# A change to a kernel

A Trainium2 kernel in Tile for eight cores. Each change is traced through the code before it is run; then its result is given, and at the end why.

## The reference

~~~python
import numpy as np
import jax
import jax.numpy as jnp
def _softmax(x, axis=-1):
    return jax.nn.softmax(x, axis=axis)
def _gelu(x):
    return jax.nn.gelu(x, approximate=True)
def _silu(x):
    return jax.nn.silu(x)
def _sigmoid(x):
    return jax.nn.sigmoid(x)
def _layernorm(x, axis=-1, eps=1e-05):
    m = jnp.mean(x, axis=axis, keepdims=True)
    v = jnp.var(x, axis=axis, keepdims=True)
    return (x - m) / jnp.sqrt(v + eps)
def _scatter_add(tgt, idx, src, axis=0):
    return tgt.at[idx].add(src)
def _segment_sum(src, seg, n):
    return jax.ops.segment_sum(src, seg, n)
kernel_name = 'mk_flamingo_gated_d1_seqx_r4_7792cc'
def setup_float32(seed: int=0):
    np.random.seed(seed)
    _w = jnp.asarray
    def _rec_inputs():
        import jax
        import jax.numpy as jnp
        _rk = jax.random.key(0)
        x = -0.0003929 + 0.9999 * jax.random.normal(jax.random.fold_in(_rk, 1), (16, 128, 1024), jnp.float32)
        _lenS = 128 - jax.random.randint(jax.random.fold_in(_rk, 7), (16,), 0, max(1, 128 // 4) + 1, jnp.int32)
        _lenS2 = 128 - jax.random.randint(jax.random.fold_in(_rk, 8), (16,), 0, max(1, 128 // 4) + 1, jnp.int32)
        _ctx_4096P = jax.random.normal(jax.random.fold_in(_rk, 11), (16, 16, 1024), jnp.float32)
        _ctx_4096c = jax.random.dirichlet(jax.random.fold_in(_rk, 511), 0.3 * jnp.ones((16,), jnp.float32), (16, 128))
        _ctx_4096t = jnp.einsum('bsk,bkd->bsd', _ctx_4096c, _ctx_4096P)
        _ctx_4096t = _ctx_4096t * jax.lax.rsqrt(jnp.mean(jnp.square(_ctx_4096t)) + 1e-12) * 0.953939
        ctx_4096 = 2.81802e-05 + 1.00001 * (_ctx_4096t + 0.3 * jax.random.normal(jax.random.fold_in(_rk, 611), (16, 128, 1024), jnp.float32))
        _g = jax.random.normal(jax.random.fold_in(_rk, 9001), (2, 1), jnp.float32)
        _g = jnp.sign(_g) * jnp.maximum(jnp.abs(_g), 1.0) + (_g == 0) * 1.0
        g_xattn = _g[0]
        g_ffn = _g[1]
        return (x, ctx_4096, g_xattn, g_ffn)
    x, ctx_4096, g_xattn, g_ffn = _rec_inputs()
    def _L0_xattn_setup():
        import jax, jax.numpy as jnp
        import numpy as np
        EMBED = 1024
        HEADS = 32
        GROUP = 4
        KV_HEADS = HEADS // GROUP
        HEAD_DIM = EMBED // HEADS
        B, S = (2, 512)
        key = jax.random.key(0)
        ks = jax.random.split(key, 7)
        scale = 0.02
        return {'queries': jax.random.normal(ks[0], (B, S, EMBED), dtype=jnp.float32), 'keys': jax.random.normal(ks[1], (B, S, EMBED), dtype=jnp.float32), 'values': jax.random.normal(ks[2], (B, S, EMBED), dtype=jnp.float32), 'Wq': jax.random.normal(ks[3], (EMBED, EMBED), dtype=jnp.float32) * scale, 'Wk': jax.random.normal(ks[4], (EMBED, KV_HEADS * HEAD_DIM), dtype=jnp.float32) * scale, 'Wv': jax.random.normal(ks[5], (EMBED, KV_HEADS * HEAD_DIM), dtype=jnp.float32) * scale, 'Wo': jax.random.normal(ks[6], (EMBED, EMBED), dtype=jnp.float32) * scale}
    _L0_xattn_all = _L0_xattn_setup()
    _L0_xattn_in = {k: v for k, v in _L0_xattn_all.items() if k in ('Wq', 'Wk', 'Wv', 'Wo')}
    del _L0_xattn_all
    def _L0_ffn_setup():
        import jax, jax.numpy as jnp
        import numpy as np
        D = 1024
        F = 2752
        B, S = (4, 512)
        key = jax.random.key(0)
        k_x, k_g, k_u, k_d = jax.random.split(key, 4)
        scale = 0.02
        return {'x': jax.random.normal(k_x, (B, S, D), dtype=jnp.float32), 'W_gate': jax.random.normal(k_g, (F, D), dtype=jnp.float32) * scale, 'W_up': jax.random.normal(k_u, (F, D), dtype=jnp.float32) * scale, 'W_down': jax.random.normal(k_d, (D, F), dtype=jnp.float32) * scale}
    _L0_ffn_all = _L0_ffn_setup()
    _L0_ffn_in = {k: v for k, v in _L0_ffn_all.items() if k in ('W_gate', 'W_up', 'W_down')}
    del _L0_ffn_all
    return {'x': x, 'ctx_4096': ctx_4096, 'g_xattn': g_xattn, 'g_ffn': g_ffn, 'L0_xattn_Wq': _L0_xattn_in['Wq'], 'L0_xattn_Wk': _L0_xattn_in['Wk'], 'L0_xattn_Wv': _L0_xattn_in['Wv'], 'L0_xattn_Wo': _L0_xattn_in['Wo'], 'L0_ffn_W_gate': _L0_ffn_in['W_gate'], 'L0_ffn_W_up': _L0_ffn_in['W_up'], 'L0_ffn_W_down': _L0_ffn_in['W_down']}
def reference_float32(x, ctx_4096, g_xattn, g_ffn, L0_xattn_Wq, L0_xattn_Wk, L0_xattn_Wv, L0_xattn_Wo, L0_ffn_W_gate, L0_ffn_W_up, L0_ffn_W_down):
    import jax
    import jax.numpy as jnp
    def _L0_xattn_ref(queries, keys, values, Wq, Wk, Wv, Wo):
        import jax, jax.numpy as jnp
        import numpy as np
        EMBED = 1024
        HEADS = 32
        GROUP = 4
        KV_HEADS = HEADS // GROUP
        HEAD_DIM = EMBED // HEADS
        B, S = (2, 512)
        b, s, _ = queries.shape
        q = (queries @ Wq).reshape(b, s, KV_HEADS, GROUP, HEAD_DIM)
        k = (keys @ Wk).reshape(b, s, KV_HEADS, HEAD_DIM)
        v = (values @ Wv).reshape(b, s, KV_HEADS, HEAD_DIM)
        scale = 1.0 / jnp.sqrt(jnp.asarray(HEAD_DIM, dtype=q.dtype))
        scores = jnp.einsum('bqhgd,bkhd->bhgqk', q, k) * scale
        attn = jax.nn.softmax(scores, axis=-1)
        out = jnp.einsum('bhgqk,bkhd->bqhgd', attn, v)
        out = out.reshape(b, s, EMBED)
        return out @ Wo
    def _L0_ffn_ref(x, W_gate, W_up, W_down):
        import jax, jax.numpy as jnp
        import numpy as np
        D = 1024
        F = 2752
        B, S = (4, 512)
        out_shape = x.shape[:-1] + (W_down.shape[0],)
        xt = x.reshape(-1, x.shape[-1])
        up = xt @ W_up.T
        gate = jax.nn.silu(xt @ W_gate.T)
        y = gate * up @ W_down.T
        return y.reshape(out_shape)
    x = x + jnp.tanh(g_xattn[0]) * _L0_xattn_ref(_layernorm(x, axis=-1), ctx_4096, ctx_4096, L0_xattn_Wq, L0_xattn_Wk, L0_xattn_Wv, L0_xattn_Wo)
    x = x + jnp.tanh(g_ffn[0]) * _L0_ffn_ref(_layernorm(x, axis=-1), L0_ffn_W_gate, L0_ffn_W_up, L0_ffn_W_down)
    return x
_drawn_inputs = setup_float32
def setup_float32(seed=0):
    import zlib
    import numpy as np
    out = dict(_drawn_inputs(seed))
    spreads = {}
    factors = {}
    for name, (base, spread) in spreads.items():
        noise = np.random.default_rng([zlib.crc32(name.encode()), seed]).standard_normal(out[name].shape)
        drawn = base * np.exp(spread * noise) if base else spread * noise
        out[name] = jnp.asarray(drawn.astype(out[name].dtype))
    for name, factor in factors.items():
        out[name] = (out[name] * factor).astype(out[name].dtype)
    return out
def setup_inputs():
    return {k: jnp.asarray(v).astype(jnp.bfloat16) for k, v in setup_float32(0).items()}
def reference(**inputs):
    out = reference_float32(**{k: v.astype(jnp.float32) for k, v in inputs.items()})
    return jax.tree.map(lambda v: v.astype(jnp.bfloat16), out)
~~~

## The kernel

This version passes the check below.

~~~python
from contextlib import ExitStack
from concourse import bass, mybir
from concourse.libnrt import (
    PhysicalAddress,
    get_dma_mask_from_physical,
    logical_to_physical_core_id,
)
BF = mybir.dt.bfloat16
F32 = mybir.dt.float32
AF = mybir.ActivationFunctionType
ALU = mybir.AluOpType
AX = mybir.AxisListType
ET = mybir.EngineType
GROUPS = [list(range(8))]
ALL8 = ("core_a", "core_b", "hbm")
PIECES = [768, 768, 640, 576]
PIECE_P = [128, 128, 128, 96]
N_ARMS = 512
EPS = 1e-5
LAST = [(0, 0, [512]), (0, 512, [512]), (1, 0, [512]), (1, 512, [256]), (1, 768, [128, 128])]
def input_shard_spec():
    return {
        "x": (ALL8, None, None),
        "ctx_4096": (ALL8, None, None),
        "L0_ffn_W_gate": (None, ALL8),
        "L0_ffn_W_up": (None, ALL8),
        "L0_ffn_W_down": (ALL8, None),
    }
def kernel(tc, ins, outs):
    nc = tc.nc
    x, ctx = ins["x"], ins["ctx_4096"]
    wq, wk, wv, wo = (ins["L0_xattn_W" + c] for c in "qkvo")
    wg, wu, wd = (ins["L0_ffn_W_" + c] for c in ("gate", "up", "down"))
    out = outs[0]
    with (
        tc.sbuf_pool(name="big", bufs=1) as big,
        tc.sbuf_pool(name="small", bufs=1) as small,
        tc.sbuf_pool(name="rot", bufs=2) as rot,
        ExitStack() as stack,
    ):
        body(tc, nc, stack, big, small, rot, x, ctx, wq, wk, wv, wo, wg, wu, wd,
             ins["g_xattn"], ins["g_ffn"], out)
def body(tc, nc, stack, big, small, rot, x, ctx, wq, wk, wv, wo, wg, wu, wd, g1, g2, out):
    pe, dve, act, pool, sp = nc.tensor, nc.vector, nc.scalar, nc.gpsimd, nc.sync
    def at(shape, off, name, dt=BF):
        return big.tile(shape, dt, name=name, offset=off)
    OW = [0, 24576, 49152, 69632]
    ctx_s = at([128, 2, 1024], 69632, "ctx_s")
    ctxT = at([128, 8, 256], 73728, "ctxT")
    xn = at([128, 2, 1024], 77824, "xn")
    xnT = at([128, 8, 256], 81920, "xnT")
    wk_s = at([128, 8, 256], 88064, "wk_s")
    wv_s = at([128, 8, 256], 92160, "wv_s")
    wq_r = at([128, 8, 1024], 49152, "wq_r")
    wq_s = at([128, 8, 2, 4, 4, 32], 96256, "wq_s")
    wo_s = at([128, 8, 1024], 112640, "wo_s")
    on = 135168
    ngu = []
    for i, w in enumerate(PIECES):
        r = w // PIECE_P[i]
        ngu.append(at([PIECE_P[i], 2, r, 128], on, f"ngu{i}"))
        on += 2 * r * 256
    nd = at([128, 2752], 146944, "nd")
    os_ = 152448
    sgu = []
    for i, w in enumerate(PIECES):
        sgu.append(at([128, 2, w], os_, f"sgu{i}"))
        os_ += 4 * w
    sd = [at([128, 11, 128], 163456 + i * 2816, f"sd{i}") for i in range(2)]
    x_s = at([128, 2, 1024], 169088, "x_s")
    qT = at([128, 2, 2, 4, 128], 173184, "qT")
    kT = at([128, 2, 256], 177280, "kT")
    V = at([128, 2, 8, 34], 178304, "V")
    x1 = at([128, 2, 1024], 187648, "x1", F32)
    act.preload_act_table_set("natural_log_exp_and_others")
    gb = small.tile([128, 2], BF, name="gb")
    act.dma_start(out=gb[:, 0:1], in_=g1[None, :].to_broadcast([128, 1]))
    act.dma_start(out=gb[:, 1:2], in_=g2[None, :].to_broadcast([128, 1]))
    for b in range(2):
        sp.dma_start(out=x_s[:, b, :], in_=x[b])
    for b in range(2):
        sp.dma_start(out=ctx_s[:, b, :], in_=ctx[b])
    sp.dma_start(out=wk_s[:], in_=wk[:, :].rearrange("(k p) n -> p k n", p=128))
    wqv = wq[:, :].rearrange("(k p) n -> p k n", p=128)
    for i, ks in ((0, slice(0, 4)), (0, slice(4, 8)), (1, slice(0, 8))):
        sp.dma_start(out=wq_r[:, ks, i * 512:(i + 1) * 512], in_=wqv[:, ks, i * 512:(i + 1) * 512])
    sp.dma_start(out=wv_s[:], in_=wv[:, :].rearrange("(k p) n -> p k n", p=128))
    def load_share(i):
        f0, w = sum(PIECES[:i]), PIECES[i]
        for j, src in enumerate((wg, wu)):
            sp.dma_start(
                out=ngu[i][:, j, :, :],
                in_=src[f0:f0 + w, :].rearrange("(p r) d -> p r d", p=PIECE_P[i]),
            )
    load_share(0)
    load_share(1)
    sp.dma_start(out=wo_s[:], in_=wo[:, :].rearrange("(k p) n -> p k n", p=128))
    load_share(2)
    load_share(3)
    sp.dma_start(out=nd[:], in_=wd[:, :])
    ident = small.tile([128, 128], BF, name="ident")
    pool.memset(ident[:], 0.0)
    pool.affine_select(out=ident[:], in_=ident[:], compare_op=ALU.not_equal, fill=1.0,
                       base=0, pattern=[[-1, 128]], channel_multiplier=1)
    eps = small.tile([128, 1], F32, name="eps")
    dve.memset(eps[:], EPS)
    dve.memset(V[:, :, :, 32:33], 1.0)
    mbuf = [small.tile([128, 4, 32], BF, name=f"mbuf{u}") for u in range(8)]
    for u in range(8):
        (pool if u > 1 else dve).memset(mbuf[u][:], 0.0)
    N = {}
    def stats(src, b, i, tag):
        if i == 0:
            N["st", tag, b] = rot.tile([128, 2, 6], F32, name="st" + tag)
        dve.bn_stats(out=N["st", tag, b][:, i, :], in_=src[:, b, i * 512:(i + 1) * 512])
    def rstd(b, tag):
        mv = N["mv", tag, b] = rot.tile([128, 2], F32, name="mv" + tag)
        dve.bn_aggr(out=mv[:], in_=N["st", tag, b][:].rearrange("p a c -> p (a c)"))
        rs = N["rs", tag, b] = rot.tile([128, 1], F32, name="rs" + tag)
        act.activation(out=rs[:], in_=mv[:, 1:2], func=AF.Ln, bias=eps[:])
        act.activation(out=rs[:], in_=rs[:], func=AF.Exp, scale=-0.5)
    def apply(src, dst, b, tag):
        dve.tensor_scalar(out=dst[:, b, :], in0=src[:, b, :], scalar1=N["mv", tag, b][:, 0:1],
                          scalar2=N["rs", tag, b][:], op0=ALU.subtract, op1=ALU.mult)
    def half_transposed(src, dst, b, c, copy):
        t = pt([128, 4, 128], BF)
        for k in range(4):
            pe.transpose(t[:, k, :], src[:, b, (4 * c + k) * 128:(4 * c + k + 1) * 128], ident[:])
        copy(out=dst[:, 4 * c:4 * c + 4, b * 128:(b + 1) * 128], in_=t[:])
    def transposed(src, dst, b, copies=(dve.tensor_copy, act.copy)):
        for c, copy in enumerate(copies):
            half_transposed(src, dst, b, c, copy)
    attn = at([128, 2, 1024], 199936, "attn")
    attnT = at([128, 8, 256], 92160, "attnT")
    x2n = at([128, 2, 1024], 88064, "x2n")
    x2nT = at([128, 8, 256], 195840, "x2nT")
    tg = small.tile([128, 2], F32, name="tg")
    WGU = [at([128, 8, 2, w], OW[i], f"WGU{i}") for i, w in enumerate(PIECES)]
    WD = [at([128, 8, 11, 128], (88064, 112640)[i], f"WD{i}") for i in range(2)]
    pp = stack.enter_context(tc.psum_pool(name="pp", bufs=3))
    pw = stack.enter_context(tc.psum_pool(name="pw", bufs=1))
    def pt(shape, dt=F32):
        return pp.tile(shape, dt, name="p")
    idle = small.tile([128, 512], BF, name="idle")
    dve.memset(idle[:], 0.0)
    def warm(n, t=None):
        t = t or pt([128, 512])
        for _ in range(n):
            pe.matmul(t[:], lhsT=idle[:, 0:128], rhs=idle[:], start=True, stop=True)
    with tc.manual_schedule(engines={ET.PE, ET.DVE, ET.Activation}):
        warm(8)
        sel = small.tile([128, 4, 128], BF, name="sel")
        sel1 = small.tile([128, 4], F32, name="sel1")
        dve.tensor_reduce(out=sel1[:], in_=ident[:].rearrange("p (h r) -> p r h", h=4)[:, 0:4, :],
                          axis=AX.X, op=ALU.add)
        dve.tensor_copy(out=sel[:], in_=sel1[:].unsqueeze(2).to_broadcast([128, 4, 128]))
        def k_proj(hq):
            t = pt([128, 256])
            for k in range(8):
                pe.matmul(t[:], lhsT=wk_s[:, k, hq * 128:(hq + 1) * 128], rhs=ctxT[:, k, :],
                          start=k == 0, stop=k == 7)
            act.copy(out=kT[:, hq, :], in_=t[:])
        def v_proj(b):
            t = pt([128, 256])
            for k in range(8):
                pe.matmul(t[:], lhsT=ctxT[:, k, b * 128:(b + 1) * 128], rhs=wv_s[:, k, :],
                          start=k == 0, stop=k == 7)
            act.copy(out=V[:, b, :, 0:32], in_=t[:].rearrange("p (h d) -> p h d", d=32))
        for b in range(2):
            stats(x_s, b, 0, "a")
            stats(x_s, b, 1, "a")
            if b:
                transposed(ctx_s, ctxT, 0)
            rstd(b, "a")
        apply(x_s, xn, 0, "a")
        transposed(ctx_s, ctxT, 1)
        apply(x_s, xn, 1, "a")
        transposed(xn, xnT, 0)
        k_proj(0)
        transposed(xn, xnT, 1)
        k_proj(1)
        def q_permute(hq, ks):
            src = wq_r[:, ks, hq * 512:(hq + 1) * 512].rearrange(
                "p k (h g d) -> p k h g d", h=4, g=4)
            for g in range(4):
                (dve if g < 2 else pool).tensor_copy(
                    out=wq_s[:, ks, hq, g, :, :], in_=src[:, :, :, g, :])
        def q_proj(hq, g):
            t = pt([128, 256])
            for k in range(8):
                pe.matmul(t[:], lhsT=wq_s[:, k, hq, g, :, :].rearrange("p h d -> p (h d)"),
                          rhs=xnT[:, k, :], start=k == 0, stop=k == 7)
                if k == 3:
                    yield
            (act.copy if g % 2 else dve.tensor_copy)(
                out=qT[:, hq, :, g, :], in_=t[:].rearrange("p (b q) -> p b q", b=2))
            yield
        def spread(gu=None, d=()):
            t, w = pt([128, 1024], BF), 0
            if gu:
                i, j = gu
                w, P = PIECES[i], PIECE_P[i]
                r = w // P
                for q in range(r):
                    pe.transpose(t[:, q * P:(q + 1) * P], ngu[i][:, j, q, :], ident[:P, :P])
            for n, q in enumerate(d):
                c = q * 128 if q < 21 else 2624
                pe.transpose(t[:, w + n * 128:w + (n + 1) * 128], nd[:, c:c + 128], ident[:])
            yield
            if gu:
                act.copy(out=sgu[i][:, j, :].rearrange("d (p r) -> d r p", r=r),
                         in_=t[:, 0:w].rearrange("d (r p) -> d r p", r=r))
            for half in range(2):
                part = [q for q in d if q // 11 == half]
                if part:
                    at0 = w + 128 * d.index(part[0])
                    (act.copy if gu else dve.tensor_copy)(
                        out=sd[half][:, part[0] % 11:part[-1] % 11 + 1, :],
                        in_=t[:, at0:at0 + 128 * len(part)].rearrange("p (n c) -> p n c", c=128))
            yield
        def send(pairs):
            views = [(d[:].rearrange("p r j w -> p r (j w)"), s_[:].rearrange("p j w -> p (j w)"))
                     for d, s_ in pairs]
            with tc.collective(replica_groups=GROUPS, shared_outs=[d for d, _ in views],
                               sems=len(views)) as cc:
                incs = [cc.remote_dma_broadcast_einops(d, s_, remote_sem=cc.sems[n],
                                                       repeat="R p c -> S p R c")
                        for n, (d, s_) in enumerate(views)]
                for n, (d, _) in enumerate(views):
                    cc.wait_inc(cc.sems[n], incs[n], acquire=[d])
        with tc.psum_pool(name="ps", bufs=2) as ps:
            U = {}
            def parts(u):
                b, hq, p = u // 4, u // 2 % 2, u % 2
                hs = [2 * p, 2 * p + 1]
                return b, hq, p, hs, [slice(32 * h, 32 * h + 32) for h in hs]
            def A(u):
                b, hq, p, hs, prs = parts(u)
                s = ps.tile([128, 2, 512], F32, name="s")
                for g in range(4):
                    for i, pr in enumerate(prs):
                        pe.matmul(s[:, i, g * 128:(g + 1) * 128], lhsT=qT[pr, hq, b, g, :],
                                  rhs=kT[pr, hq, b * 128:(b + 1) * 128],
                                  start=True, stop=True, tile_position=(pr.start, 0))
                dve.tensor_reduce(out=mbuf[u][:, hs[0]:hs[0] + 2, 0:4],
                                  in_=s[:].rearrange("p h (g k) -> p h g k", g=4),
                                  axis=AX.X, op=ALU.max, negate=True)
            def B(u):
                mt = pt([128, 128], BF)
                pe.transpose(mt[:], mbuf[u][:].rearrange("p a c -> p (a c)"), ident[:])
                mT = rot.tile([128, 128], BF, name="mT")
                act.copy(out=mT[:], in_=mt[:])
                U[u, "m"] = mT
            def C(u):
                b, hq, p, hs, prs = parts(u)
                st_ = U[u, "st"] = ps.tile([128, 2, 512], F32, name="s")
                for i, pr in enumerate(prs):
                    pe.matmul(st_[:, i, :], lhsT=kT[pr, hq, b * 128:(b + 1) * 128],
                              rhs=qT[pr, hq, b, :, :].rearrange("p g q -> p (g q)"),
                              start=True, stop=False, tile_position=(pr.start, 0))
            def X(u):
                b, hq, p, hs, prs = parts(u)
                mT, st_ = U[u, "m"], U[u, "st"]
                for g in range(4):
                    for i, pr in enumerate(prs):
                        pe.matmul(st_[:, i, g * 128:(g + 1) * 128], lhsT=sel[pr, g, :],
                                  rhs=mT[pr, :], start=False, stop=g == 3,
                                  tile_position=(pr.start, 0))
                P = at([128, 2, 4, 128], 179392 + 2048 * (u % 4), f"P{u}")
                act.activation(out=P[:].rearrange("p h g q -> p h (g q)"), in_=st_[:],
                               func=AF.Exp, scale=32.0 ** -0.5)
                U[u, "P"] = P
            def O(u):
                if (u, "o") not in U:
                    U[u, "o"] = pt([128, 512])
                return U[u, "o"][:, 0:264].rearrange("p (e d) -> p e d", d=33)
            def H(u):
                O(u)
                warm(1, U[u, "o"])
            def D(u):
                b, hq, p, hs, prs = parts(u)
                P = U[u, "P"]
                o = O(u)
                for e in range(8):
                    pe.matmul(o[:, e, :], lhsT=P[:, e // 4, e % 4, :],
                              rhs=V[:, b, hq * 4 + hs[e // 4], 0:33], start=True, stop=True)
            def E(u):
                b, hq, p, hs, prs = parts(u)
                o = O(u)
                rc = rot.tile([128, 8], F32, name="rc")
                dve.reciprocal(out=rc[:], in_=o[:, :, 32])
                c0 = hq * 512 + p * 256
                dve.tensor_tensor(
                    out=attn[:, b, c0:c0 + 256].rearrange("p (e d) -> p e d", d=32),
                    in0=o[:, :, 0:32], in1=rc[:].unsqueeze(2).to_broadcast([128, 8, 32]),
                    op=ALU.mult)
            def wo_half(b, hf, own=True):
                t = pw.tile([128, 512], F32, name="w") if own else pt([128, 512])
                for k in range(8):
                    pe.matmul(t[:], lhsT=attnT[:, k, b * 128:(b + 1) * 128],
                              rhs=wo_s[:, k, hf * 512:(hf + 1) * 512], start=k == 0, stop=k == 7)
                    if k == 3:
                        yield
                sl = slice(hf * 512, (hf + 1) * 512)
                dve.scalar_tensor_tensor(out=x1[:, b, sl], in0=t[:], scalar=tg[:, 0:1],
                                         in1=x_s[:, b, sl], op0=ALU.mult, op1=ALU.add)
                yield
                stats(x1, b, hf, "b")
                yield
            def run(steps):
                for f in steps:
                    next(f)
            q1 = [q_proj(1, g) for g in range(4)]
            w0 = [wo_half(0, 0), wo_half(0, 1)]
            w1 = [wo_half(1, 0, False), wo_half(1, 1)]
            gu = [spread((i, j)) for i in range(4) for j in range(2)]
            q0 = [q_proj(0, g) for g in range(4)]
            q_permute(0, slice(0, 4))
            run([q0[0], q0[1]])
            q_permute(0, slice(4, 8))
            run([q0[0], q0[1], q0[2], q0[2]])
            gf = small.tile([128, 2], F32, name="gf")
            dve.tensor_scalar(out=gf[:], in0=gb[:], scalar1=20.0, scalar2=-20.0, op0=ALU.min, op1=ALU.max)
            act.activation(out=gf[:], in_=gf[:], func=AF.Exp, scale=2.0)
            dve.tensor_scalar(out=gf[:], in0=gf[:], scalar1=1.0, scalar2=None, op0=ALU.add)
            dve.reciprocal(out=gf[:], in_=gf[:])
            dve.tensor_scalar(out=tg[:], in0=gf[:], scalar1=-2.0, scalar2=1.0, op0=ALU.mult, op1=ALU.add)
            run([q0[3], q0[3]])
            A(0)
            q_permute(1, slice(0, 8))
            run([q1[0], q1[0]])
            B(0)
            C(0)
            A(1)
            run([q1[1], q1[1]])
            X(0)
            run([q1[2], q1[2]])
            B(1)
            C(1)
            run([q1[3], q1[3]])
            v_proj(0)
            fill = {
                1: lambda: run([gu[0], gu[0], gu[1]]),
                2: lambda: v_proj(1),
                3: lambda: (half_transposed(attn, attnT, 0, 0, act.copy), run([gu[2]])),
                4: lambda: run([w0[0]]),
                5: lambda: (half_transposed(attn, attnT, 0, 1, act.copy), run([w0[0]])),
                6: lambda: run([w0[1]]),
                7: lambda: (half_transposed(attn, attnT, 1, 0, act.copy), run([w0[1]])),
            }
            for u in range(1, 8):
                if u < 7:
                    A(u + 1)
                X(u)
                D(u - 1)
                E(u - 1)
                fill[u]()
                if u < 7:
                    B(u + 1)
                    C(u + 1)
                if u == 1:
                    run([gu[1]])
                    send([(WGU[0], sgu[0])])
                if u == 3:
                    run([gu[2]])
            D(7)
            E(7)
            run([w0[0], w0[1], w1[0], gu[3], gu[3]])
            send([(WGU[1], sgu[1])])
            half_transposed(attn, attnT, 1, 1, act.copy)
            rstd(0, "b")
            apply(x1, x2n, 0, "b")
        hT = at([128, 22, 256], 173184, "hT")
        dve.memset(hT[0:64, 21, :], 0.0)
        pf = stack.enter_context(tc.psum_pool(name="pf", bufs=4))
        def gate_up(t, i, q, cols):
            for gu in range(2):
                for k in range(8):
                    pe.matmul(t[:, gu, cols], lhsT=WGU[i][:, k, gu, q * 128:(q + 1) * 128],
                              rhs=x2nT[:, k, cols], start=k == 0, stop=k == 7)
        def swish(t, j):
            gs = rot.tile([128, 256], BF, name="gs", bufs=3)
            act.activation(out=gs[:], in_=t[:, 0, :], func=AF.Silu)
            dve.tensor_tensor(out=hT[:, j, :], in0=gs[:], in1=t[:, 1, :], op=ALU.mult)
        first = [pf.tile([128, 2, 256], F32, name="f") for _ in range(4)]
        run([w1[0], w1[0], w1[1]])
        transposed(x2n, x2nT, 0)
        run([w1[1], w1[1]])
        rstd(1, "b")
        apply(x1, x2n, 1, "b")
        for q in range(4):
            gate_up(first[q], 0, q, slice(0, 128))
        transposed(x2n, x2nT, 1)
        for q in range(4):
            gate_up(first[q], 0, q, slice(128, 256))
            swish(first[q], q)
            run([gu[4 + q], gu[4 + q]])
        send([(WGU[2], sgu[2]), (WGU[3], sgu[3])])
        for i in range(4):
            for q in range(4 if i == 0 else 0, PIECES[i] // 128):
                t = pf.tile([128, 2, 256], F32, name="f")
                gate_up(t, i, q, slice(0, 256))
                swish(t, 6 * i + q if i < 3 else 17 + q)
                if i == 1 and q < 4:
                    run(2 * [spread(None, list(range(6 * q, min(6 * q + 6, 22))))])
                    if q == 3:
                        send([(WD[0], sd[0]), (WD[1], sd[1])])
        WH = at([128, 8, 128], 135168, "WH")
        for gu in range(2):
            dve.tensor_copy(out=WH[:, :, gu * 64:(gu + 1) * 64], in_=WGU[3][:, :, gu, 512:576])
        t = pf.tile([128, 256], F32, name="f")
        for k in range(8):
            pe.matmul(t[:], lhsT=WH[:, k, :], rhs=x2nT[:, k, :], start=k == 0, stop=k == 7)
        gs = rot.tile([128, 256], BF, name="gs", bufs=3)
        act.activation(out=gs[64:128, :], in_=t[0:64, :], func=AF.Silu)
        dve.tensor_tensor(out=hT[64:128, 21, :], in0=gs[64:128, :], in1=t[64:128, :], op=ALU.mult)
    outv = out[:, :, :].rearrange("(r b) p d -> b p r d", b=2)
    off, rv, ys = 0, [], []
    for n, (b, c0, widths) in enumerate(LAST):
        w = sum(widths)
        rv.append(at([128, 8, w], 16 * off, f"rv{n}"))
        ys.append(at([128, w], 169088 + 2 * off, f"y{n}"))
        off += w
    with tc.collective(replica_groups=GROUPS, shared_outs=[r[:] for r in rv],
                       sems=sum(len(ws) for _, _, ws in LAST)) as cc:
        sems = iter(cc.sems)
        for n, (b, c0, widths) in enumerate(LAST):
            lo, used = 0, []
            for w in widths:
                cols = slice(lo, lo + w)
                t = pt([128, w])
                c = c0 + lo
                for j in range(22):
                    pe.matmul(t[:], lhsT=hT[:, j, b * 128:(b + 1) * 128],
                              rhs=WD[j // 11][:, c // 128:(c + w) // 128, j % 11, :],
                              start=j == 0, stop=j == 21)
                dve.scalar_tensor_tensor(out=ys[n][:, cols], in0=t[:], scalar=tg[:, 1:2],
                                         in1=x1[:, b, c:c + w], op0=ALU.mult, op1=ALU.add)
                used.append(next(sems))
                lo += w
                store = outv[b][:, :, c0:c0 + lo] if lo == sum(widths) else None
                gather(tc, nc, cc, used, ys[n], rv[n], cols, store)
def lanes(arm, rank):
    base = arm.logical - arm.logical % 8
    src, to = (logical_to_physical_core_id(base + r, arm.node_id_4, trn_type="TRN2")
               for r in (rank, 0))
    return PhysicalAddress.from_phys(to), get_dma_mask_from_physical(src, to)
def gather(tc, nc, cc, sems, y, rv, cols, store):
    for arm in tc.SwitchCoreId([ET.Pool, ET.SP], n=N_ARMS):
        rank = arm.logical % 8
        if rank:
            pa, mask = lanes(arm, rank)
            cc.remote_dma(rv[:, rank, cols], y[:, cols], remote_sem=sems[-1], pid=pa.pnc,
                          routing_id=pa.rid, dma_engine_mask=mask)
        elif store is not None:
            cc.wait_entry_barrier(synchronizes=[rv[:]])
            nc.sync.dma_start(out=store[:, 0, :], in_=y[:])
            total = sum(lanes(arm, r)[1].bit_count() for r in range(1, 8))
            for sem in sems:
                cc.wait_inc(sem, total, acquire=[rv[:]])
            nc.sync.dma_start(out=store[:, 1:8, :], in_=rv[:, 1:8, :])
~~~

## The check

Each version is built for the chip and then run in the instruction-level simulator with its race detector on. The run must end, and the outputs must be finite and agree with the reference within bounds. A version can fail by a data race, a semaphore race, a deadlock, NaN or inf, wrong values, a read of memory that it has not written, or a refusal by the build. The simulator fills memory that was never written with NaN and refuses most reads of bytes that still belong to an earlier tile. Tile gives a tile its slot at its first write; tiles of one tag take their slots in the order in which the code first writes them, while other ready work may be reordered; a deadlock over slots is found when the kernel is built. The race detector takes semaphore waits and drains, with what follows from them, as order. Queue order serves between TensorE's matmuls and transposes, except in the row-tile case below; on another engine it does not order a compute instruction's write after an earlier compute instruction's read, whatever the distance. It also counts as data races, when nothing orders them, two engines on one PSUM bank and 32-partition quadrant, reads included; two matmuls from different row tiles of one tiling mode into one bank and quadrant; and two Pool instructions in which different Q7 cores both read or both write the same 16 partitions, the cores being counted from each operand's start partition. A wait on an engine's compute instruction covers its earlier compute instructions. Most reads of SBUF or PSUM bytes last written under another tensor's name are refused, padding included.

## Change 1, to the kernel above

~~~diff
--- before.py
+++ after.py
@@ -13,8 +13,8 @@
 ET = mybir.EngineType
 GROUPS = [list(range(8))]
 ALL8 = ("core_a", "core_b", "hbm")
-PIECES = [768, 768, 640, 576]
-PIECE_P = [128, 128, 128, 96]
+FS = 344
+ROWS = [128, 128, 88]
 N_ARMS = 512
 EPS = 1e-5
 LAST = [(0, 0, [512]), (0, 512, [512]), (1, 0, [512]), (1, 512, [256]), (1, 768, [128, 128])]
@@ -22,8 +22,8 @@
     return {
         "x": (ALL8, None, None),
         "ctx_4096": (ALL8, None, None),
-        "L0_ffn_W_gate": (None, ALL8),
-        "L0_ffn_W_up": (None, ALL8),
+        "L0_ffn_W_gate": (ALL8, None),
+        "L0_ffn_W_up": (ALL8, None),
         "L0_ffn_W_down": (ALL8, None),
     }
 def kernel(tc, ins, outs):
@@ -44,7 +44,7 @@
     pe, dve, act, pool, sp = nc.tensor, nc.vector, nc.scalar, nc.gpsimd, nc.sync
     def at(shape, off, name, dt=BF):
         return big.tile(shape, dt, name=name, offset=off)
-    OW = [0, 24576, 49152, 69632]
+    OW = [0, 32768, 65536]
     ctx_s = at([128, 2, 1024], 69632, "ctx_s")
     ctxT = at([128, 8, 256], 73728, "ctxT")
     xn = at([128, 2, 1024], 77824, "xn")
@@ -54,18 +54,10 @@
     wq_r = at([128, 8, 1024], 49152, "wq_r")
     wq_s = at([128, 8, 2, 4, 4, 32], 96256, "wq_s")
     wo_s = at([128, 8, 1024], 112640, "wo_s")
-    on = 135168
-    ngu = []
-    for i, w in enumerate(PIECES):
-        r = w // PIECE_P[i]
-        ngu.append(at([PIECE_P[i], 2, r, 128], on, f"ngu{i}"))
-        on += 2 * r * 256
-    nd = at([128, 2752], 146944, "nd")
-    os_ = 152448
-    sgu = []
-    for i, w in enumerate(PIECES):
-        sgu.append(at([128, 2, w], os_, f"sgu{i}"))
-        os_ += 4 * w
+    ngu = [at([128, 2, -(-n // 32), 256], 135168 + 4096 * i, f"ngu{i}") for i, n in enumerate(ROWS)]
+    ndm = at([128, 8, 256], 146432, "ndm")
+    ndr = at([128, 8, 88], 150528, "ndr")
+    sgu = [at([128, 16 * n + n % 32 // 3], 151936 + 4096 * i, f"sgu{i}") for i, n in enumerate(ROWS)]
     sd = [at([128, 11, 128], 163456 + i * 2816, f"sd{i}") for i in range(2)]
     x_s = at([128, 2, 1024], 169088, "x_s")
     qT = at([128, 2, 2, 4, 128], 173184, "qT")
@@ -86,22 +78,29 @@
         sp.dma_start(out=wq_r[:, ks, i * 512:(i + 1) * 512], in_=wqv[:, ks, i * 512:(i + 1) * 512])
     sp.dma_start(out=wv_s[:], in_=wv[:, :].rearrange("(k p) n -> p k n", p=128))
     def load_share(i):
-        f0, w = sum(PIECES[:i]), PIECES[i]
+        f0, n = sum(ROWS[:i]), ROWS[i]
         for j, src in enumerate((wg, wu)):
-            sp.dma_start(
-                out=ngu[i][:, j, :, :],
-                in_=src[f0:f0 + w, :].rearrange("(p r) d -> p r d", p=PIECE_P[i]),
-            )
+            for q in range(4):
+                cols = slice(256 * q, 256 * q + 256)
+                full = n // 32
+                sp.dma_start(
+                    out=ngu[i][32 * q:32 * q + 32, j, 0:full, :],
+                    in_=src[f0:f0 + 32 * full, cols].rearrange("(c f) e -> f c e", f=32))
+                if n % 32:
+                    sp.dma_start(out=ngu[i][32 * q:32 * q + n % 32, j, full, :],
+                                 in_=src[f0 + 32 * full:f0 + n, cols])
     load_share(0)
     load_share(1)
     sp.dma_start(out=wo_s[:], in_=wo[:, :].rearrange("(k p) n -> p k n", p=128))
     load_share(2)
-    load_share(3)
-    sp.dma_start(out=nd[:], in_=wd[:, :])
+    wdv = wd[:, :].rearrange("d (r f) -> d r f", f=FS)
+    sp.dma_start(out=ndm[:], in_=wdv[:, :, 0:256])
+    sp.dma_start(out=ndr[:], in_=wdv[:, :, 256:344])
     ident = small.tile([128, 128], BF, name="ident")
     pool.memset(ident[:], 0.0)
     pool.affine_select(out=ident[:], in_=ident[:], compare_op=ALU.not_equal, fill=1.0,
                        base=0, pattern=[[-1, 128]], channel_multiplier=1)
+    pool.memset(ngu[2][:, :, 2, :], 0.0)
     eps = small.tile([128, 1], F32, name="eps")
     dve.memset(eps[:], EPS)
     dve.memset(V[:, :, :, 32:33], 1.0)
@@ -124,8 +123,10 @@
                           scalar2=N["rs", tag, b][:], op0=ALU.subtract, op1=ALU.mult)
     def half_transposed(src, dst, b, c, copy):
         t = pt([128, 4, 128], BF)
-        for k in range(4):
-            pe.transpose(t[:, k, :], src[:, b, (4 * c + k) * 128:(4 * c + k + 1) * 128], ident[:])
+        for k in range(4 * c, 4 * c + 4):
+            cols = (src[:, b, :].rearrange("p (d k) -> p k d", k=8)[:, k, :] if src is x2n
+                    else src[:, b, k * 128:(k + 1) * 128])
+            pe.transpose(t[:, k % 4, :], cols, ident[:])
         copy(out=dst[:, 4 * c:4 * c + 4, b * 128:(b + 1) * 128], in_=t[:])
     def transposed(src, dst, b, copies=(dve.tensor_copy, act.copy)):
         for c, copy in enumerate(copies):
@@ -135,7 +136,7 @@
     x2n = at([128, 2, 1024], 88064, "x2n")
     x2nT = at([128, 8, 256], 195840, "x2nT")
     tg = small.tile([128, 2], F32, name="tg")
-    WGU = [at([128, 8, 2, w], OW[i], f"WGU{i}") for i, w in enumerate(PIECES)]
+    WGU = [at([128, 8, 2, 8, n], OW[i], f"WGU{i}") for i, n in enumerate(ROWS)]
     WD = [at([128, 8, 11, 128], (88064, 112640)[i], f"WD{i}") for i in range(2)]
     pp = stack.enter_context(tc.psum_pool(name="pp", bufs=3))
     pw = stack.enter_context(tc.psum_pool(name="pw", bufs=1))
@@ -160,12 +161,12 @@
                 pe.matmul(t[:], lhsT=wk_s[:, k, hq * 128:(hq + 1) * 128], rhs=ctxT[:, k, :],
                           start=k == 0, stop=k == 7)
             act.copy(out=kT[:, hq, :], in_=t[:])
-        def v_proj(b):
-            t = pt([128, 256])
+        def v_proj(b, hq):
+            t = pt([128, 128])
             for k in range(8):
-                pe.matmul(t[:], lhsT=ctxT[:, k, b * 128:(b + 1) * 128], rhs=wv_s[:, k, :],
+                pe.matmul(t[:], lhsT=ctxT[:, k, b * 128:(b + 1) * 128], rhs=wv_s[:, k, hq * 128:(hq + 1) * 128],
                           start=k == 0, stop=k == 7)
-            act.copy(out=V[:, b, :, 0:32], in_=t[:].rearrange("p (h d) -> p h d", d=32))
+            act.copy(out=V[:, b, 4 * hq:4 * hq + 4, 0:32], in_=t[:].rearrange("p (h d) -> p h d", d=32))
         for b in range(2):
             stats(x_s, b, 0, "a")
             stats(x_s, b, 1, "a")
@@ -195,32 +196,36 @@
             (act.copy if g % 2 else dve.tensor_copy)(
                 out=qT[:, hq, :, g, :], in_=t[:].rearrange("p (b q) -> p b q", b=2))
             yield
-        def spread(gu=None, d=()):
-            t, w = pt([128, 1024], BF), 0
-            if gu:
-                i, j = gu
-                w, P = PIECES[i], PIECE_P[i]
-                r = w // P
-                for q in range(r):
-                    pe.transpose(t[:, q * P:(q + 1) * P], ngu[i][:, j, q, :], ident[:P, :P])
-            for n, q in enumerate(d):
-                c = q * 128 if q < 21 else 2624
-                pe.transpose(t[:, w + n * 128:w + (n + 1) * 128], nd[:, c:c + 128], ident[:])
-            yield
-            if gu:
-                act.copy(out=sgu[i][:, j, :].rearrange("d (p r) -> d r p", r=r),
-                         in_=t[:, 0:w].rearrange("d (r p) -> d r p", r=r))
+        def flip_gu(i, j):
+            n = ROWS[i]
+            rows = sgu[i][:, 0:16 * n].rearrange("p (j k f) -> p j k f", j=2, k=8)
+            src = ngu[i][:, j].rearrange("p c (d k) -> p c k d", k=8)
+            if n % 32:
+                for k in range(8):
+                    at0 = (8 * j + k) * n + n // 32 * 32
+                    dve.transpose(out=sgu[i][:, at0:at0 + 32], in_=src[:, n // 32, k, :])
+            for c in range(n // 32):
+                dve.transpose(out=rows[:, j, :, 32 * c:32 * c + 32], in_=src[:, c, :, :])
+        def d_columns(q):
+            if q < 16:
+                return ndm[:, q % 8, 128 * (q // 8):128 * (q // 8) + 128]
+            c = (q - 16) * 128 if q < 21 else 576
+            return ndr[:].rearrange("p r f -> p (r f)")[:, c:c + 128]
+        def spread(qs):
+            t = pt([128, 1024], BF)
+            for n, q in enumerate(qs):
+                pe.transpose(t[:, n * 128:(n + 1) * 128], d_columns(q), ident[:])
             for half in range(2):
-                part = [q for q in d if q // 11 == half]
+                part = [q for q in qs if q // 11 == half]
                 if part:
-                    at0 = w + 128 * d.index(part[0])
-                    (act.copy if gu else dve.tensor_copy)(
-                        out=sd[half][:, part[0] % 11:part[-1] % 11 + 1, :],
-                        in_=t[:, at0:at0 + 128 * len(part)].rearrange("p (n c) -> p n c", c=128))
-            yield
+                    at0 = 128 * qs.index(part[0])
+                    act.copy(out=sd[half][:, part[0] % 11:part[-1] % 11 + 1, :],
+                             in_=t[:, at0:at0 + 128 * len(part)].rearrange("p (n c) -> p n c", c=128))
+        def send_gu(*pieces):
+            send([(WGU[i][:].rearrange("p r j k f -> p r (j k f)"), sgu[i][:, 0:16 * ROWS[i]])
+                  for i in pieces])
         def send(pairs):
-            views = [(d[:].rearrange("p r j w -> p r (j w)"), s_[:].rearrange("p j w -> p (j w)"))
-                     for d, s_ in pairs]
+            views = [(d, s_) for d, s_ in pairs]
             with tc.collective(replica_groups=GROUPS, shared_outs=[d for d, _ in views],
                                sems=len(views)) as cc:
                 incs = [cc.remote_dma_broadcast_einops(d, s_, remote_sem=cc.sems[n],
@@ -242,6 +247,10 @@
                         pe.matmul(s[:, i, g * 128:(g + 1) * 128], lhsT=qT[pr, hq, b, g, :],
                                   rhs=kT[pr, hq, b * 128:(b + 1) * 128],
                                   start=True, stop=True, tile_position=(pr.start, 0))
+                U[u, "s"] = s
+            def R(u):
+                b, hq, p, hs, prs = parts(u)
+                s = U[u, "s"]
                 dve.tensor_reduce(out=mbuf[u][:, hs[0]:hs[0] + 2, 0:4],
                                   in_=s[:].rearrange("p h (g k) -> p h g k", g=4),
                                   axis=AX.X, op=ALU.max, negate=True)
@@ -294,15 +303,15 @@
                     out=attn[:, b, c0:c0 + 256].rearrange("p (e d) -> p e d", d=32),
                     in0=o[:, :, 0:32], in1=rc[:].unsqueeze(2).to_broadcast([128, 8, 32]),
                     op=ALU.mult)
-            def wo_half(b, hf, own=True):
-                t = pw.tile([128, 512], F32, name="w") if own else pt([128, 512])
+            def wo_half(b, hf, t=None):
+                t = pw.tile([128, 512], F32, name="w")[:] if t is None else t
                 for k in range(8):
-                    pe.matmul(t[:], lhsT=attnT[:, k, b * 128:(b + 1) * 128],
+                    pe.matmul(t, lhsT=attnT[:, k, b * 128:(b + 1) * 128],
                               rhs=wo_s[:, k, hf * 512:(hf + 1) * 512], start=k == 0, stop=k == 7)
                     if k == 3:
                         yield
                 sl = slice(hf * 512, (hf + 1) * 512)
-                dve.scalar_tensor_tensor(out=x1[:, b, sl], in0=t[:], scalar=tg[:, 0:1],
+                dve.scalar_tensor_tensor(out=x1[:, b, sl], in0=t, scalar=tg[:, 0:1],
                                          in1=x_s[:, b, sl], op0=ALU.mult, op1=ALU.add)
                 yield
                 stats(x1, b, hf, "b")
@@ -312,8 +321,6 @@
                     next(f)
             q1 = [q_proj(1, g) for g in range(4)]
             w0 = [wo_half(0, 0), wo_half(0, 1)]
-            w1 = [wo_half(1, 0, False), wo_half(1, 1)]
-            gu = [spread((i, j)) for i in range(4) for j in range(2)]
             q0 = [q_proj(0, g) for g in range(4)]
             q_permute(0, slice(0, 4))
             run([q0[0], q0[1]])
@@ -326,91 +333,113 @@
             dve.reciprocal(out=gf[:], in_=gf[:])
             dve.tensor_scalar(out=tg[:], in0=gf[:], scalar1=-2.0, scalar2=1.0, op0=ALU.mult, op1=ALU.add)
             run([q0[3], q0[3]])
+            q_permute(1, slice(0, 8))
             A(0)
-            q_permute(1, slice(0, 8))
+            R(0)
             run([q1[0], q1[0]])
             B(0)
             C(0)
             A(1)
+            R(1)
+            flip_gu(0, 0)
+            flip_gu(0, 1)
+            send_gu(0)
             run([q1[1], q1[1]])
             X(0)
             run([q1[2], q1[2]])
             B(1)
             C(1)
             run([q1[3], q1[3]])
-            v_proj(0)
+            v_proj(0, 0)
+            def post(u):
+                D(u)
+                E(u)
             fill = {
-                1: lambda: run([gu[0], gu[0], gu[1]]),
-                2: lambda: v_proj(1),
-                3: lambda: (half_transposed(attn, attnT, 0, 0, act.copy), run([gu[2]])),
-                4: lambda: run([w0[0]]),
-                5: lambda: (half_transposed(attn, attnT, 0, 1, act.copy), run([w0[0]])),
-                6: lambda: run([w0[1]]),
-                7: lambda: (half_transposed(attn, attnT, 1, 0, act.copy), run([w0[1]])),
+                1: lambda: (v_proj(0, 1), post(0)),
+                2: lambda: (post(1), v_proj(1, 0)),
+                3: lambda: (post(2), half_transposed(attn, attnT, 0, 0, act.copy), v_proj(1, 1)),
+                4: lambda: (post(3), run([w0[0]])),
+                5: lambda: (post(4), half_transposed(attn, attnT, 0, 1, act.copy), run([w0[0]])),
+                6: lambda: (post(5), run([w0[1]])),
+                7: lambda: (post(6), half_transposed(attn, attnT, 1, 0, act.copy), run([w0[1]])),
             }
             for u in range(1, 8):
                 if u < 7:
                     A(u + 1)
+                    R(u + 1)
                 X(u)
-                D(u - 1)
-                E(u - 1)
                 fill[u]()
                 if u < 7:
                     B(u + 1)
                     C(u + 1)
-                if u == 1:
-                    run([gu[1]])
-                    send([(WGU[0], sgu[0])])
-                if u == 3:
-                    run([gu[2]])
-            D(7)
-            E(7)
-            run([w0[0], w0[1], w1[0], gu[3], gu[3]])
-            send([(WGU[1], sgu[1])])
+                if u == 6:
+                    flip_gu(1, 0)
+            t1 = ps.tile([128, 2, 512], F32, name="s")
+            w1 = [wo_half(1, hf, t1[:, hf, :]) for hf in range(2)]
+            post(7)
+            run([w1[0], w0[0], w0[1], w1[1]])
             half_transposed(attn, attnT, 1, 1, act.copy)
             rstd(0, "b")
             apply(x1, x2n, 0, "b")
+            run([w1[0], w1[0]])
+            half_transposed(x2n, x2nT, 0, 0, act.copy)
+            half_transposed(x2n, x2nT, 0, 1, act.copy)
+            run([w1[1], w1[1]])
+            rstd(1, "b")
+            apply(x1, x2n, 1, "b")
+            flip_gu(1, 1)
+            send_gu(1)
         hT = at([128, 22, 256], 173184, "hT")
-        dve.memset(hT[0:64, 21, :], 0.0)
+        pool.memset(hT[0:64, 21, :], 0.0)
         pf = stack.enter_context(tc.psum_pool(name="pf", bufs=4))
-        def gate_up(t, i, q, cols):
+        def gate_up(t, lhs, cols):
             for gu in range(2):
                 for k in range(8):
-                    pe.matmul(t[:, gu, cols], lhsT=WGU[i][:, k, gu, q * 128:(q + 1) * 128],
+                    pe.matmul(t[:, gu, cols], lhsT=lhs(gu, k),
                               rhs=x2nT[:, k, cols], start=k == 0, stop=k == 7)
+        def piece(i, q):
+            return lambda gu, k: WGU[i][:, q, gu, k, :]
         def swish(t, j):
             gs = rot.tile([128, 256], BF, name="gs", bufs=3)
             act.activation(out=gs[:], in_=t[:, 0, :], func=AF.Silu)
             dve.tensor_tensor(out=hT[:, j, :], in0=gs[:], in1=t[:, 1, :], op=ALU.mult)
         first = [pf.tile([128, 2, 256], F32, name="f") for _ in range(4)]
-        run([w1[0], w1[0], w1[1]])
-        transposed(x2n, x2nT, 0)
-        run([w1[1], w1[1]])
-        rstd(1, "b")
-        apply(x1, x2n, 1, "b")
         for q in range(4):
-            gate_up(first[q], 0, q, slice(0, 128))
+            gate_up(first[q], piece(0, q), slice(0, 128))
         transposed(x2n, x2nT, 1)
         for q in range(4):
-            gate_up(first[q], 0, q, slice(128, 256))
+            gate_up(first[q], piece(0, q), slice(128, 256))
             swish(first[q], q)
-            run([gu[4 + q], gu[4 + q]])
-        send([(WGU[2], sgu[2]), (WGU[3], sgu[3])])
-        for i in range(4):
-            for q in range(4 if i == 0 else 0, PIECES[i] // 128):
+            if q < 2:
+                flip_gu(2, q)
+        send_gu(2)
+        WH = at([128, 8, 1408], 137216, "WH")
+        def gather_rest(gu, ks):
+            src = WGU[2][:, :, gu, ks, :].rearrange("p r k f -> p k r f")
+            dve.tensor_copy(out=WH[:, ks, 640 * gu:640 * gu + 616].rearrange("p k (r f) -> p k r f", f=88),
+                            in_=src[:, :, 0:7, :])
+            dve.tensor_copy(out=WH[:, ks, 640 * gu + 616:640 * gu + 640], in_=src[:, :, 7, 0:24])
+            dve.tensor_copy(out=WH[:, ks, 1280 + 64 * gu:1344 + 64 * gu], in_=src[:, :, 7, 24:88])
+        for i in range(2):
+            for q in range(0 if i else 4, 8):
                 t = pf.tile([128, 2, 256], F32, name="f")
-                gate_up(t, i, q, slice(0, 256))
-                swish(t, 6 * i + q if i < 3 else 17 + q)
-                if i == 1 and q < 4:
-                    run(2 * [spread(None, list(range(6 * q, min(6 * q + 6, 22))))])
-                    if q == 3:
-                        send([(WD[0], sd[0]), (WD[1], sd[1])])
-        WH = at([128, 8, 128], 135168, "WH")
-        for gu in range(2):
-            dve.tensor_copy(out=WH[:, :, gu * 64:(gu + 1) * 64], in_=WGU[3][:, :, gu, 512:576])
+                gate_up(t, piece(i, q), slice(0, 256))
+                swish(t, 8 * i + q)
+                if i == 0:
+                    spread(list(range(6 * q - 24, min(6 * q - 18, 22))))
+                    if q == 7:
+                        send([(WD[h][:].rearrange("p r j w -> p r (j w)"),
+                               sd[h][:].rearrange("p j w -> p (j w)")) for h in range(2)])
+                elif q > 3:
+                    for gu in range(2):
+                        gather_rest(gu, slice(2 * q - 8, 2 * q - 6))
+        for q in range(5):
+            t = pf.tile([128, 2, 256], F32, name="f")
+            gate_up(t, lambda gu, k: WH[:, k, 640 * gu + 128 * q:640 * gu + 128 * q + 128], slice(0, 256))
+            swish(t, 16 + q)
         t = pf.tile([128, 256], F32, name="f")
         for k in range(8):
-            pe.matmul(t[:], lhsT=WH[:, k, :], rhs=x2nT[:, k, :], start=k == 0, stop=k == 7)
+            pe.matmul(t[:], lhsT=WH[:, k, 1280:1408], rhs=x2nT[:, k, :], start=k == 0, stop=k == 7)
         gs = rot.tile([128, 256], BF, name="gs", bufs=3)
         act.activation(out=gs[64:128, :], in_=t[0:64, :], func=AF.Silu)
         dve.tensor_tensor(out=hT[64:128, 21, :], in0=gs[64:128, :], in1=t[64:128, :], op=ALU.mult)
~~~

### Trace

**Step 1. The diff, hunk by hunk.**
- Constants: `FS`, `ROWS = [128,128,88]` replace `PIECES`. Gate and up are now sharded by rows (344 x 1024 per core).
- Layout: `OW`, `ngu`, `ndm`, `ndr`, `sgu`, and three `WGU` tiles of shape [128,8,2,8,n].
- `load_share`: quadrant-wise DMAs on SP. `nd` is replaced by two loads.
- A new `pool.memset(ngu[2][:, :, 2, :], 0.0)`.
- `half_transposed`: x2n columns are taken with stride 8.
- `v_proj(b, hq)` handles half the heads.
- `flip_gu` uses `dve.transpose`; `d_columns` and `spread` handle down only; `send_gu` is new.
- `A` is split into `A` and `R`; `wo_half` takes a PSUM view; `t1` uses tag "s".
- Fill schedule, `post`, and the positions of the sends.
- FFN: `piece`, a larger `WH`, `gather_rest`, and the `hT` memset on Pool.

**Step 2. SBUF ranges.** ngu0 is 2*4*256*2 = 4096 B at 135168, ngu1 ends at 143360, and ngu2 is 3072 B, ending at 146432. ndm ends at 150528 and ndr at 151936. sgu0 and sgu1 end at 156032 and 160128. sgu2 holds 1408+8 elements, 2832 B, ending at 162960, below sd at 163456. WGU0 and WGU1 take 32768 B each, and WGU2 takes 22528 B, ending exactly at WD0's 88064. WH is 22528 B from 137216 to 159744, short of sgu2 and sd. These fit.

**Step 3. Does the flip give the right contraction order?** ngu[32q+f', j, c, e] = w[32c+f', 256q+e]. With e = 8d+k, the 32x32 transpose leaves partition 32q+d, column f', holding w[f, 256q+8d+k] = w[f, 8p+k]. `"p (d k) -> p k d"` on x2n gives partition d, element 8d+k. They agree, and attn, xn and ctx keep the old form. The Trainium skill's VectorE page says the DVE transposes 32x32 blocks independently, which is what is used here.

**Step 4. The 24-row tail in sgu2.** For j=0, k=0, at0 = 64 and the write covers 64..95, eight columns past 88. k=7 spills into 704..711, the first columns of j=1. The later full-chunk writes `rows[:, j, :, 32 * c:...]` cover columns 0..63 of every k, and flip_gu(2,1) covers j=1, k=0. The final spill is 1408..1415, inside the padding and not sent. The tail is laid out correctly provided ngu[2] chunk 2 holds the weights.

**Step 5. Who writes ngu[2] chunk 2, and in which order?** For i=2, n=88, full=2. `ngu[i][32 * q:32 * q + n % 32, j, full, :]` loads rows 64..87 into chunk index 2, partitions 32q..32q+23. That is `load_share(2)`, traced before `ident` is built. Afterwards comes `pool.memset(ngu[2][:, :, 2, :], 0.0)`, which covers all 128 partitions, both j, and all of chunk 2. Dependencies follow code order, so the DMA and the memset form a write-after-write pair in which the memset lands second. No later DMA reloads chunk 2, and flip_gu(2, j) reads it as zeros. The eight unloaded rows per quadrant did need a fill, but the loaded 24 are erased too.

**Step 6. Consequence of step 5.** sgu2 columns f = 64..87 are zero for gate and up on every core. `gather_rest` copies them into WH, so 8*24 = 192 of the 2752 hidden units become silu(0)*0 = 0. All stays finite. A preactivation has std about 0.02*32 = 0.64, and a hidden value about 0.24 rms. The full FFN output is about sqrt(2752)*0.02*0.24 = 0.25, so the missing part is about sqrt(192)*0.02*0.24 = 0.067 before a tanh of at least 0.76. That leaves 0.05 or more rms on an output of rms about 1, many times bf16 rounding.

**Step 7. Does attnT collide with wv_s?** attnT and wv_s both occupy 92160..96256. fill[3] runs `half_transposed(attn, attnT, 0, 0, act.copy), v_proj(1, 1)`, so attnT's first write stands in the code before wv_s's last read. Under slot allocation the ACT copy waits for wv_s's release, which needs the v_proj(1,1) matmuls on PE. Do these need that copy? Tag "p" order is o1, v10, mt3, o2, transpose tile, v11 over three slots. v11 reuses mt3's slot, freed by `act.copy(out=mT...)`, which is earlier on ACT. PE thus reaches the matmuls, and ACT follows. With per-engine manual order there is no cycle. How the manual schedule treats such an inversion is not in the printed lines, so some deadlock risk remains.

**Step 8. V, P and s slots.** D(0) and D(1) use heads 0..3 of b=0, written by v_proj(0,0). D(2) follows v_proj(0,1) in fill 1; D(4) follows v_proj(1,0); D(6) follows v_proj(1,1). P(4) reuses P(0)'s bytes after D(0). Tag "s" alternates A and C tiles; t1 takes A(7)'s slot after R(7). PSUM is 3+1+4 = 8 banks, then 3+1+4 with pf.

**Step 9. Generators.** w0[0] and w0[1] each get two steps in the fills and one after. w1[0] and w1[1] run k=0..3 after half (1,0) was transposed in fill 7, and k=4..7 after half (1,1). Their groups are open together but lie in t1's two separate banks, so one group's `start` cannot clear the other's bits; the Trainium skill's PSUM page puts the zero region at one bank. Stats precede each rstd.

**Step 10. Hidden order against down.** Blocks 0..15 use f 128i.. of rank q, while `d_columns` takes ndm[:, q%8, 128*(q//8)...]. The rest is 8*88 = 704 = 5*128+64, with 616+24 = 640 in the five blocks and 64 left. Block 21 takes columns 576..703, and hT[0:64,21] is zero. This matches. WH overwrites sgu0 and sgu1 after their sends, and ndm and ndr after spread.

**Step 11. Pool instructions.** The new memsets start at partition 0, as do their neighbours, so each Q7 core stays on its own 16 partitions.

**Step 12. Weighing.** The memset over loaded rows is certain on every schedule and yields finite wrong numbers. The attnT/wv_s inversion could surface earlier, as a build-time deadlock, but step 7 finds no cycle. The forecast is wrong values, from 192 erased hidden units.

Verdict before the run: it gives wrong values (chance of passing: 5 in 100).

### Result

The version gave wrong values.

~~~text
AssertionError: relative error 7.900117e-02 > 2e-2
assert 0.0790011677723918 < 0.02
~~~

## Trying a fix

Step 5 found the fault: `pool.memset(ngu[2][:, :, 2, :], 0.0)` follows `load_share(2)` and erases its loaded rows. Step 6's 192 zeroed hidden units are the finite error behind 7.900117e-02 against 2e-2. The fill has to precede those DMAs.

~~~diff
--- before.py
+++ after.py
@@ -93,4 +93,5 @@
     load_share(1)
     sp.dma_start(out=wo_s[:], in_=wo[:, :].rearrange("(k p) n -> p k n", p=128))
+    pool.memset(ngu[2][:, :, 2, :], 0.0)
     load_share(2)
     wdv = wd[:, :].rearrange("d (r f) -> d r f", f=FS)
@@ -101,5 +102,4 @@
     pool.affine_select(out=ident[:], in_=ident[:], compare_op=ALU.not_equal, fill=1.0,
                        base=0, pattern=[[-1, 128]], channel_multiplier=1)
-    pool.memset(ngu[2][:, :, 2, :], 0.0)
     eps = small.tile([128, 1], F32, name="eps")
     dve.memset(eps[:], EPS)
~~~

With the memset first, the tail DMAs overwrite 24 rows of each quadrant and leave zeros in the other eight, so every transposed block is written and holds its weights. The DMAs wait for one Pool instruction that waits for nothing, so no cycle arises, and no space is added. The measured 0.079 is somewhat above step 6's estimate, which leaves room for a second fault, but the recounted hidden order, tail spills and slots show none. Chance of passing: 88 in 100.

The patched version passed the check.

The pass confirms that the late memset was the whole fault; the patched version was not run on a chip. The patch cures it and keeps all of the change. Its cost is the eight tail DMAs' wait for the memset on Pool, a dependency that the padding needs.

## Why change 1 failed

The deciding rule is that two writes to the same bytes take effect in code order, which Tile's tracking of dependencies preserves: a fill for padding that also covers the loaded bytes has to stand before the partial load. Before the change no memset touched `ngu`, and `ident[:P, :P]` kept the transposes to loaded partitions, so no padding was needed. A chip would run the same ordered writes and get the same wrong values (not run).

The trace in hindsight. The forecast was right, by the real cause. Steps 5 and 6 decided it, and both hold. Step 6's estimate, 0.05 or more, is of the size of the measured 0.079.

Step 7 left open a deadlock through attnT over wv_s, with the builder's treatment unseen. The patched version keeps that order and passes, so the build accepts it. The layout claims of steps 3, 4 and 10 are also borne out by that pass.

To carry over. When padding of a partly loaded tile is filled by a memset over the whole chunk, check that the memset stands before the loads in the code; Tile keeps whichever write the code puts last.
